# A change to a kernel

A Trainium2 kernel in Tile for eight cores. Each change is traced through the code before it is run; then its result is given, and at the end why.

## The inputs

From the reference program:

~~~python
kernel_name = 'mk_xattn_ffn_d1_seqx_r8_068f8f'
~~~

The reference program's inputs, by name, type and shape, before any split over the cores:

~~~text
x: bfloat16 [8, 128, 512]
ctx_4096: bfloat16 [8, 128, 512]
L0_xattn_Wq: bfloat16 [512, 4096]
L0_xattn_Wk: bfloat16 [512, 512]
L0_xattn_Wv: bfloat16 [512, 512]
L0_xattn_Wo: bfloat16 [4096, 512]
L0_ffn_w_gate: bfloat16 [1376, 512]
L0_ffn_w_up: bfloat16 [1376, 512]
L0_ffn_w_down: bfloat16 [512, 1376]
~~~

## The kernel

This version passes the check below.

~~~python
from concourse import mybir
from concourse.libnrt import PhysicalAddress
from concourse.masks import make_identity
from concourse.replica_groups import get_dma_mask_from_physical, logical_to_physical_core_id
F32 = mybir.dt.float32
BF16 = mybir.dt.bfloat16
U16 = mybir.dt.uint16
I32 = mybir.dt.int32
I16 = mybir.dt.int16
ALU = mybir.AluOpType
ACTF = mybir.ActivationFunctionType
AX = mybir.AxisListType
H = 512
I_ALL = 1376
IS = I_ALL // 8
NCH = 11
ISP = IS + 4
IW = NCH * 128
WGU = 4 * 2 * ISP
WDC = NCH * 64
QMAX = 65535.0
MAGIC = 12582912.0
EPS = 1e-5
ATT_SCALE = 1.0 / (128.0 ** 0.5)
def input_shard_spec():
    ax = ("core_a", "core_b", "hbm")
    return {
        "x": (ax, None, None),
        "ctx_4096": (ax, None, None),
        "L0_ffn_w_gate": (ax, None),
        "L0_ffn_w_up": (ax, None),
        "L0_ffn_w_down": (ax, None),
    }
def kernel(tc, ins, outs):
    nc = tc.nc
    groups = [list(range(8))]
    out = outs[0]
    with (
        tc.sbuf_pool(name="const", bufs=1) as cst,
        tc.sbuf_pool(name="big", bufs=1) as big,
    ):
        wsend = big.tile([128, WGU], BF16, name="wsend")
        wdsend = big.tile([128, WDC], BF16, name="wdsend")
        wall = big.tile([128, 8, WGU], BF16, name="wall")
        wdall = big.tile([128, 8, WDC], BF16, name="wdall")
        rx = [big.tile([n, 9, 1], F32, name=f"rx{i}") for i, n in enumerate((2, 2, 6))]
        osend = [big.tile([128, H // 2], BF16, name=f"osend{i}") for i in range(2)]
        oall = [big.tile([128, 7, H // 2], BF16, name=f"oall{i}") for i in range(2)]
        xt = big.tile([128, H], BF16, name="xt")
        ct = big.tile([128, H], BF16, name="ct")
        wk = big.tile([128, 4, 512], BF16, name="wk")
        wv = big.tile([128, 4, 512], BF16, name="wv")
        wq = [big.tile([128, 4, 1024], BF16, name=f"wq{g}") for g in range(4)]
        wo = [big.tile([128, 8, 512], BF16, name=f"wo{g}") for g in range(4)]
        wgu_n = big.tile([128, 3, 512], BF16, name="wgu_n")
        wd_n = big.tile([128, 704], BF16, name="wd_n")
        wz = big.tile([128, 256], BF16, name="wz")
        nc.vector.memset(wz[:], 0.0)
        nc.vector.memset(wgu_n[:, 2, :], 0.0)
        kview = ins["L0_xattn_Wk"][:, :].rearrange("(c p) n -> p c n", p=128)
        vview = ins["L0_xattn_Wv"][:, :].rearrange("(c p) n -> p c n", p=128)
        qview = ins["L0_xattn_Wq"][:, :].rearrange("(c p) n -> p c n", p=128)
        oview = ins["L0_xattn_Wo"][:, :].rearrange("(h p) n -> p h n", p=128)
        wg_d, wu_d, wd_d = ins["L0_ffn_w_gate"], ins["L0_ffn_w_up"], ins["L0_ffn_w_down"]
        nc.sync.dma_start(out=xt[:], in_=ins["x"][0])
        nc.scalar.dma_start(out=ct[:], in_=ins["ctx_4096"][0])
        nc.sync.dma_start(out=wk[:, :, 0:256], in_=kview[:, :, 0:256])
        nc.scalar.dma_start(out=wk[:, :, 256:512], in_=kview[:, :, 256:512])
        nc.sync.dma_start(out=wq[0][:, :, 0:512], in_=qview[:, :, 0:512])
        nc.sync.dma_start(out=wv[:], in_=vview)
        nc.sync.dma_start(out=wgu_n[:, 0, :], in_=wg_d[0:128, :])
        nc.sync.dma_start(out=wq[0][:, :, 512:1024], in_=qview[:, :, 512:1024])
        nc.sync.dma_start(out=wgu_n[:, 1, :], in_=wu_d[0:128, :])
        for g in range(3):
            for lo in (0, 512):
                nc.sync.dma_start(out=wq[g + 1][:, :, lo:lo + 512],
                                  in_=qview[:, :, (g + 1) * 1024 + lo:(g + 1) * 1024 + lo + 512])
            if g == 0:
                nc.sync.dma_start(out=wgu_n[0:44, 2, :], in_=wg_d[128:IS, :])
                nc.sync.dma_start(out=wgu_n[64:108, 2, :], in_=wu_d[128:IS, :])
            if g == 1:
                nc.sync.dma_start(out=wd_n[0:64, :], in_=wd_d[:, 0:704])
                nc.sync.dma_start(out=wd_n[64:128, :], in_=wd_d[:, I_ALL - 704:I_ALL])
            nc.sync.dma_start(out=wo[g][:], in_=oview[:, g * 8:g * 8 + 8, :])
        nc.sync.dma_start(out=wo[3][:], in_=oview[:, 24:32, :])
        identb = cst.tile([128, 128], BF16, name="identb")
        identf = cst.tile([128, 128], F32, name="identf")
        mask2 = cst.tile([2, 3], F32, name="mask2")
        mask6 = cst.tile([6, 6], F32, name="mask6")
        nhalf = cst.tile([128, 1], F32, name="nhalf")
        make_identity(nc, identb[:])
        make_identity(nc, identf[:])
        nc.gpsimd.memset(nhalf[:], -0.5)
        for r in rx:
            nc.vector.memset(r[:, 8, :], 0.0)
        def ln_stats(src, tag):
            st6 = cst.tile([128, 6], F32, name=f"st6{tag}")
            mv = cst.tile([128, 2], F32, name=f"mv{tag}")
            rstd = cst.tile([128, 1], F32, name=f"rstd{tag}")
            nc.vector.bn_stats(st6[:], src)
            nc.vector.bn_aggr(mv[:], st6[:])
            ve = cst.tile([128, 1], F32, name=f"ve{tag}")
            nc.vector.tensor_scalar(ve[:], mv[:, 1:2], EPS, None, ALU.add)
            nc.gpsimd.tensor_tensor(rstd[:], ve[:], nhalf[:], ALU.pow)
            return mv, rstd
        with tc.manual_schedule(), tc.collective(
            replica_groups=groups,
            sems=11,
            shared_outs=[wall[:], wdall[:], *(r[:, 0:8, :] for r in rx), *(o[:] for o in oall)],
        ) as cc:
            sem_w, sem_d, *sem_x = cc.sems
            sem_o = sem_x[3:9]
            with (
                tc.sbuf_pool(name="att", bufs=2) as att,
                tc.psum_pool(name="pacc", bufs=1) as pacc,
                tc.psum_pool(name="ptr", bufs=2) as ptr,
                tc.psum_pool(name="pmm", bufs=2) as pmm,
                tc.psum_pool(name="psc", bufs=2) as psc,
            ):
                hsT = big.tile([128, 4, 256], BF16, name="hsT")
                def warm_a(n):
                    wp = psc.tile([128, 2, 256], F32, name="ss")
                    for _ in range(n):
                        nc.tensor.matmul(wp[:, 0, :], lhsT=wz[:, 0:128], rhs=wz[:], start=True, stop=True)
                kT = big.tile([128, 4, 256], BF16, name="kT")
                vt = big.tile([128, 2, 512], BF16, name="vt")
                kps = [pmm.tile([128, 512], F32, name="mm") for _ in range(2)]
                def k_proj(t, heads):
                    for kvh in heads:
                        for c in range(4):
                            nc.tensor.matmul(
                                kps[t][:, kvh * 128:(kvh + 1) * 128],
                                lhsT=wk[:, c, kvh * 128:(kvh + 1) * 128],
                                rhs=hsT[:, c, t * 128:(t + 1) * 128], start=c == 0, stop=c == 3)
                warm_a(11)
                tps = ptr.tile([128, 8, 128], BF16, name="tps")
                for c in range(4):
                    nc.tensor.transpose(tps[:, c, :], ct[:, c * 128:(c + 1) * 128], identb[:])
                mv, rstd = ln_stats(xt[:], "a")
                nc.scalar.copy(hsT[:, :, 0:128], tps[:, 0:4, :])
                warm_a(3)
                xn = big.tile([128, H], BF16, name="xn")
                nc.vector.tensor_scalar(xn[:], xt[:], mv[:, 0:1], rstd[:], ALU.subtract, ALU.mult)
                k_proj(0, (0,))
                tps = ptr.tile([128, 8, 128], BF16, name="tps")
                for c in range(4):
                    nc.tensor.transpose(tps[:, c, :], xn[:, c * 128:(c + 1) * 128], identb[:])
                k_proj(0, (1, 2, 3))
                nc.vector.tensor_copy(hsT[:, :, 128:256], tps[:, 0:4, :])
                nc.scalar.copy(kT[:, :, 0:128], kps[0][:].rearrange("p (a b) -> p a b", a=4))
                k_proj(1, range(4))
                nc.scalar.copy(kT[:, :, 128:256], kps[1][:].rearrange("p (a b) -> p a b", a=4))
                nc.vector.memset(mask2[:, 0:1], 1.0 / QMAX)
                nc.vector.tensor_copy(mask2[:, 1:2], identf[0:2, 1:2])
                nc.vector.tensor_copy(mask2[:, 2:3], identf[0:2, 0:1])
                idp = identf[0:6, 0:6].rearrange("p (a b) -> p b a", b=2)
                nc.vector.tensor_copy(mask6[:, 3:6], idp[:, 1, :])
                nc.vector.tensor_tensor(mask6[:, 0:3], idp[:, 0, :], idp[:, 1, :], ALU.add)
                nc.vector.tensor_scalar(mask6[:, 0:3], mask6[:, 0:3], 1.0 / QMAX, None, ALU.mult)
                def v_proj(t, cr=range(4)):
                    if cr[0] == 0:
                        vps[t] = pmm.tile([128, 512], F32, name="mm")
                    for c in cr:
                        nc.tensor.matmul(vps[t][:], lhsT=hsT[:, c, t * 128:(t + 1) * 128],
                                         rhs=wv[:, c, :], start=c == 0, stop=c == 3)
                    if cr[-1] == 3:
                        nc.scalar.copy(vt[:, t, :], vps[t][:])
                vps = {}
                acc = [pacc.tile([128, 512], F32, name=f"acc{hf}")[:, 0:256] for hf in range(2)]
                for hf in range(2):
                    nc.tensor.matmul(acc[hf], lhsT=identb[:], rhs=xt[:, hf * 256:hf * 256 + 256],
                                     start=True, stop=False)
                def q_proj(i, defer=False):
                    qT = att.tile([128, 4, 128], BF16, name="qT", bufs=3)
                    g, b = divmod(i, 2)
                    ps = pmm.tile([128, 512], F32, name="mm")
                    p2 = ptr.tile([128, 8, 128], BF16, name="tps")[:].rearrange("p a b -> p (a b)").bitcast(F32) if i == 1 else ps[:]
                    for j in range(4):
                        hh = b * 4 + j
                        dst = p2 if j > 1 else ps[:]
                        for c in range(4):
                            nc.tensor.matmul(
                                dst[:, j * 128:(j + 1) * 128],
                                lhsT=wq[g][:, c, hh * 128:(hh + 1) * 128],
                                rhs=hsT[:, c, 128:256], start=c == 0, stop=c == 3)
                        if i == 1 and j % 2:
                            nc.vector.tensor_scalar(qT[:, j - 1:j + 1, :].rearrange("p a b -> p (a b)"),
                                                    dst[:, j * 128 - 128:j * 128 + 128], ATT_SCALE, None, ALU.mult)
                            if j == 1:
                                quant_am(1, 0, 4)
                    def evac():
                        if i in (2, 7):
                            nc.vector.tensor_scalar(qT[:].rearrange("p a b -> p (a b)"), ps[:], ATT_SCALE, None, ALU.mult)
                        elif i != 1:
                            nc.scalar.activation(qT[:].rearrange("p a b -> p (a b)"), ps[:], ACTF.Copy, scale=ATT_SCALE)
                    if defer:
                        return qT, evac
                    evac()
                    return qT
                def scores(i, qT, mid=None, half=None, ahalf=None):
                    g = i // 2
                    P = att.tile([128, 4, 256], BF16, name="P", bufs=3)
                    nm = att.tile([128, 4], F32, name="nm", bufs=3)
                    rs = att.tile([128, 4], F32, name="rs", bufs=3)
                    ri = att.tile([128, 4], F32, name="ri", bufs=3)
                    Pn = att.tile([128, 4, 256], BF16, name="Pn", bufs=3)
                    sss = []
                    for b in range(2):
                        ss = psc.tile([128, 2, 256], F32, name="ss")
                        sss.append(ss)
                        for j in range(2):
                            nc.tensor.matmul(ss[:, j, :], lhsT=qT[:, b * 2 + j, :], rhs=kT[:, g, :],
                                             start=True, stop=True)
                        nc.vector.tensor_reduce(nm[:, b * 2:b * 2 + 2], ss[:], AX.X, ALU.max, negate=True)
                        if half and b == 0:
                            half()
                    if mid:
                        mid()
                    for b in range(2):
                        if ahalf and b:
                            ahalf()
                        for j in range(2):
                            h = b * 2 + j
                            nc.scalar.activation(P[:, h, :], sss[b][:, j, :], ACTF.Exp,
                                                 bias=nm[:, h:h + 1], accum_out=rs[:, h:h + 1])
                    def fin(dve=(), act=(), parts=range(2), hook=None):
                        for b in parts:
                            nc.vector.reciprocal(ri[:, b * 2:b * 2 + 2], rs[:, b * 2:b * 2 + 2])
                            if hook and b:
                                hook()
                            for j in range(2):
                                h = b * 2 + j
                                if h in act:
                                    nc.scalar.activation(Pn[:, h, :], P[:, h, :], ACTF.Copy, scale=ri[:, h:h + 1])
                                    continue
                                eng = nc.vector if h in dve else nc.gpsimd
                                eng.tensor_scalar(Pn[:, h, :], P[:, h, :], ri[:, h:h + 1], 1.0,
                                                  ALU.mult, ALU.mult)
                        return Pn
                    return fin
                def flat(ap):
                    return ap.rearrange("p a b -> p (a b)")
                def p_tr(Pn, last=False, flip=0):
                    pT = att.tile([128, 2, 512], BF16, name="pT")
                    tps = ptr.tile([128, 8, 128], BF16, name="tps")
                    tp2 = ptr.tile([128, 8, 128], BF16, name="tps") if last else tps
                    for t in range(2):
                        dst = tp2 if t else tps
                        for j in range(4):
                            nc.tensor.transpose(dst[:, t * 4 + j, :], Pn[:, j, t * 128:(t + 1) * 128], identb[:])
                        if last:
                            (nc.scalar.copy if t ^ flip else nc.vector.tensor_copy)(
                                pT[:, t, :], flat(dst[:, t * 4:t * 4 + 4, :]))
                    if not last:
                        nc.vector.tensor_copy(flat(pT[:]), flat(tps[:]))
                    return pT
                def pv(i, pT, split=False, cp=nc.vector.tensor_copy):
                    g = i // 2
                    oT = att.tile([128, 4, 128], BF16, name="oT")
                    ps = pmm.tile([128, 512], F32, name="mm")
                    if not split:
                        for t in range(2):
                            nc.tensor.matmul(ps[:], lhsT=vt[:, t, g * 128:(g + 1) * 128], rhs=pT[:, t, :],
                                             start=t == 0, stop=t == 1)
                        cp(flat(oT[:]), ps[:])
                        return oT
                    ss = psc.tile([128, 2, 256], F32, name="ss")
                    for hf, dst in enumerate((ps[:, 0:256], ss[:, 0, :])):
                        for t in range(2):
                            nc.tensor.matmul(dst, lhsT=vt[:, t, g * 128:(g + 1) * 128],
                                             rhs=pT[:, t, hf * 256:hf * 256 + 256],
                                             start=t == 0, stop=t == 1)
                        (nc.scalar.copy if hf else nc.vector.tensor_copy)(flat(oT[:, 2 * hf:2 * hf + 2, :]), dst)
                    return oT
                def wo_mm(i, oT, heads=range(4)):
                    g, b = divmod(i, 2)
                    order = [(j, hf) for j in heads for hf in range(2)]
                    if i == 7:
                        order = [(j, hf) for hf in range(2) for j in heads]
                    for j, hf in order:
                        nc.tensor.matmul(acc[hf], lhsT=oT[:, j, :],
                                         rhs=wo[g][:, b * 4 + j, hf * 256:hf * 256 + 256],
                                         start=False, stop=i == 7 and j == 3)
                qw = {}
                def quant_1(k, lo, w):
                    src = (wgu_n[:].rearrange("p a b -> p (a b)") if k < 3 else wd_n[:])[:, lo:lo + w]
                    nb = w // 32
                    am = att.tile([128, nb], F32, name=f"am{k}", bufs=1)
                    sc = att.tile([128, nb], F32, name=f"sc{k}", bufs=1)
                    iv = att.tile([128, nb], F32, name=f"iv{k}", bufs=1)
                    qi = att.tile([128, w], I16, name=f"qi{k}", bufs=1)
                    wf = att.tile([128, w if k < 3 else 848], BF16, name=f"wf{k}", bufs=1)
                    if k == 3:
                        nc.gpsimd.memset(wf[:, 704:848], 0.0)
                        qw["d"] = wf
                        wf = wf[:, 0:704]
                    s3 = src.rearrange("p (n b) -> p n b", b=32)
                    qw[k] = (s3, sc, iv, qi, wf, nb, am)
                def quant_am(k, lo, hi):
                    s3, am = qw[k][0], qw[k][6]
                    nc.vector.tensor_reduce(am[:, lo:hi], s3[:, lo:hi, :], AX.X, ALU.max, apply_absolute_value=True)
                def quant_1b(k):
                    s3, sc, iv, qi, wf, nb, am = qw[k]
                    nc.vector.tensor_scalar(sc[:], am[:], 1.0 / 7.0, 1e-12, ALU.mult, ALU.max)
                def quant_1c(k):
                    s3, sc, iv, qi, wf, nb, am = qw[k]
                    nc.vector.reciprocal(iv[:], sc[:])
                def quant_2(k, eng):
                    s3, sc, iv, qi, wf, nb, _ = qw[k]
                    eng.tensor_tensor(qi[:].rearrange("p (n b) -> p n b", b=32), s3,
                                      iv[:].unsqueeze(2).broadcast_to([128, nb, 32]), ALU.mult)
                def quant_3(k, eng=nc.vector):
                    s3, sc, iv, qi, wf, nb, _ = qw[k]
                    eng.tensor_scalar(qi[:], qi[:], -8.0, 7.0, ALU.max, ALU.min)
                    nc.gpsimd.tensor_tensor(wf[:].rearrange("p (n b) -> p n b", b=32),
                                            qi[:].rearrange("p (n b) -> p n b", b=32),
                                            sc[:].unsqueeze(2).broadcast_to([128, nb, 32]), ALU.mult)
                d4 = wsend[:].rearrange("p (j c u k) -> p c u k j", j=16, c=4, u=2)
                wdp = att.tile([128, 12, 64], BF16, name="wdp", bufs=1)
                def wd_perm(eng):
                    wv4 = wdp[:].rearrange("p k (r j) -> p r k j", j=16)
                    for k0, nk in ((0, 10), (10, 2)):
                        src = qw["d"][:, 16 * k0:16 * k0 + 4 * IS].rearrange("p (r f) -> p r f", f=IS)
                        eng(wv4[:, :, k0:k0 + nk, :],
                            src[:, :, 0:nk * 16].rearrange("p r (k j) -> p r k j", j=16))
                def quant_b(k):
                    wf = qw[k][4]
                    tps = ptr.tile([128, 8, 128], BF16, name="tps")
                    if k < 3:
                        for c in range(4):
                            nc.tensor.transpose(tps[:, c, :], wf[:, c * 128:(c + 1) * 128], identb[:])
                        if k < 2:
                            nc.scalar.copy(d4[:, :, k, 0:8, :],
                                           tps[:, 0:4, :].rearrange("p c (k j) -> p c k j", j=16))
                        else:
                            for u in range(2):
                                nc.scalar.copy(d4[:, :, u, 8:11, :], tps[:, 0:4, u * 64:u * 64 + 48].rearrange(
                                    "p c (k j) -> p c k j", j=16))
                        return
                    tps2 = ptr.tile([128, 8, 128], BF16, name="tps")
                    wdf = wdp[:].rearrange("p k f -> p (k f)")
                    for k in range(NCH):
                        nc.tensor.transpose((tps2 if k > 7 else tps)[:, k % 8, :], wdf[:, k * 64:k * 64 + 128],
                                            identb[:])
                    return tps, tps2
                def wd_evac(tt):
                    d3 = wdsend[:].rearrange("p (k f) -> p k f", k=NCH)
                    for tp, k0, nk in ((tt[0], 0, 8), (tt[1], 8, 3)):
                        for lo in (0, 64):
                            nc.scalar.copy(d3[lo:lo + 64, k0:k0 + nk, :], tp[lo:lo + 64, 0:nk, lo:lo + 64])
                qTs, fin, Pn, oT = {}, {}, {}, None
                qTs[0] = q_proj(0)
                v_proj(0)
                quant_1(0, 0, 512)
                quant_am(0, 0, 16)
                quant_1b(0)
                quant_1c(0)
                quant_2(0, nc.gpsimd)
                quant_3(0, nc.gpsimd)
                fin[0] = scores(0, qTs[0])
                v_proj(1, range(2))
                quant_1(1, 512, 512)
                qTs[1] = q_proj(1)
                quant_am(1, 4, 16)
                v_proj(1, range(2, 4))
                Pn[0] = fin[0](act=(1, 3), dve=(0, 2), hook=lambda: quant_1b(1))
                def q_half():
                    quant_1c(1)
                    quant_2(1, nc.gpsimd)
                def q2():
                    qTs[2] = q_proj(2)
                fin[1] = scores(1, qTs[1], q2, q_half)
                for i in range(4):
                    if i == 0:
                        fin[1](parts=(0,))
                    pT = p_tr(Pn[i])
                    if i == 2:
                        quant_b(1)
                        quant_1(3, 0, 704)
                        quant_am(3, 0, 22)
                        quant_1b(3)
                    if i == 1:
                        quant_1(2, 1024, 512)
                        quant_am(2, 0, 16)
                        quant_1b(2)
                        quant_1c(2)
                    if i == 0:
                        Pn[1] = fin[1](parts=(1,), act=(3,), dve=(2,))
                        qTs[3], q3_evac = q_proj(3, True)
                    else:
                        Pn[i + 1] = fin[i + 1](act=(3,))
                        if i == 1:
                            quant_2(2, nc.gpsimd)
                        if i == 2:
                            quant_3(2)
                            quant_1c(3)
                        if i == 3:
                            quant_3(3)
                    if i == 1:
                        quant_b(0)
                    if oT is not None:
                        wo_mm(i - 1, oT)
                    if i == 3:
                        quant_b(2)
                        inc_g = cc.remote_dma_broadcast_einops(wall[:], wsend[:], remote_sem=sem_w,
                                                               repeat="R p f -> S p R f")
                    if i == 0:
                        def mid0():
                            qTs["o"] = pv(0, pT, cp=nc.scalar.copy)
                            q3_evac()
                        fin[2] = scores(2, qTs[2], mid0)
                        oT = qTs["o"]
                        quant_3(1)
                    else:
                        if i == 1:
                            late = []
                            oT = pv(i, pT, cp=lambda *a: late.append(a))
                        if i == 1:
                            def mid1():
                                qTs[4], qTs["e"] = q_proj(4, True)
                            fin[3] = scores(3, qTs[3], mid1, None, lambda: qTs["e"]())
                        else:
                            def half2():
                                qTs["o"] = pv(i, pT)
                            def mid2():
                                qTs[i + 3], qTs["e"] = q_proj(i + 3, True)
                            fin[i + 2] = scores(i + 2, qTs[i + 2], mid2, half2, lambda: qTs["e"]())
                            oT = qTs["o"]
                        if i == 1:
                            nc.vector.tensor_copy(*late[0])
                    if i == 2:
                        quant_2(3, nc.gpsimd)
                pT = p_tr(Pn[4])
                Pn[5] = fin[5]()
                wo_mm(3, oT)
                fin[6] = scores(6, qTs[6])
                oT = pv(4, pT)
                qTs[7] = q_proj(7)
                pT = p_tr(Pn[5], True)
                Pn[6] = fin[6](act=(1, 3))
                wo_mm(4, oT, range(2))
                fin[7] = scores(7, qTs[7])
                oT5 = pv(5, pT)
                pT = p_tr(Pn[6])
                wo_mm(4, oT, range(2, 4))
                wo_mm(5, oT5, range(2))
                Pn[7] = fin[7](dve=(1, 3), act=(2,))
                wd_perm(nc.gpsimd.tensor_copy)
                oT = pv(6, pT, True)
                wo_mm(5, oT5, range(2, 4))
                pT = p_tr(Pn[7], True, 1)
                wo_mm(6, oT, range(2))
                oT7 = pv(7, pT, True)
                wo_mm(6, oT, range(2, 4))
                wo_mm(7, oT7)
                wd_ps = quant_b(3)
                cc.wait_inc(sem_w, inc_g, acquire=[wall[:]])
                x1 = big.tile([128, H], F32, name="x1")
                xh = big.tile([128, H], BF16, name="xh")
                xj = [big.tile([128, H], BF16, name=f"xj{k}") for k in range(2)]
                st62 = cst.tile([128, 2, 6], F32, name="st62")
                mv = cst.tile([128, 2], F32, name="mvb")
                rstd = cst.tile([128, 1], F32, name="rstdb")
                ve = cst.tile([128, 1], F32, name="veb")
                rm = cst.tile([128, 2], F32, name="rm")
                hsl = [slice(0, 256), slice(256, 512)]
                for hf in range(2):
                    nc.vector.bn_stats(st62[:, hf, :], acc[hf])
                    nc.scalar.copy(xh[:, hsl[hf]], acc[hf])
                nc.vector.bn_aggr(mv[:], st62[:])
                nc.vector.tensor_scalar(ve[:], mv[:, 1:2], EPS, None, ALU.add)
                nc.gpsimd.tensor_tensor(rstd[:], ve[:], nhalf[:], ALU.pow)
                for k, sign in enumerate((1.0, -1.0)):
                    nc.vector.tensor_scalar(xj[k][:], xh[:], sign, -3.0e38, ALU.mult, ALU.max,
                                            accum_out=rm[:, k:k + 1])
                for hf in range(2):
                    nc.scalar.copy(x1[:, hsl[hf]], acc[hf])
                wd_evac(wd_ps)
                st0 = cst.tile([128, 2], F32, name="st0")
                nc.vector.tensor_scalar(st0[:, 0:1], rm[:, 0:1], mv[:, 0:1], rstd[:], ALU.subtract, ALU.mult)
                nc.vector.tensor_scalar(st0[:, 1:2], rm[:, 1:2], mv[:, 0:1], rstd[:], ALU.add, ALU.mult)
                hn = big.tile([128, H], F32, name="hn")
                wm = pmm.tile([128, 512], F32, name="mm")
                for _ in range(5):
                    nc.tensor.matmul(wm[:], lhsT=identb[:], rhs=wv[:, 0, :], start=True, stop=True)
            with (
                tc.sbuf_pool(name="ffn", bufs=1) as ffn,
                tc.psum_pool(name="pgu", bufs=1, reuse_waits="tile") as pgu,
            ):
                ub = [pgu.tile([128, 512], F32, name=f"ub{r}") for r in range(4)]
                gb = [pgu.tile([128, 512], F32, name=f"gb{r}") for r in range(4)]
                wscr = [3]
                def warm(n, w=512):
                    for _ in range(n):
                        nc.tensor.matmul(ub[wscr[0]][:, 0:w], lhsT=identb[:], rhs=wv[:, 0, 0:w], start=True, stop=True)
                def small(n, tag):
                    return ffn.tile([128, n], F32, name=tag)
                class Exch:
                    def __init__(self, k, n):
                        self.k, self.n = k, n
                        i = (2, 0, 2)[k]
                        self.w = 3 if n == 2 else 6
                        self.pt = gb[i][0:n, 384:512]
                        self.pb = gb[i + 1][:, 384 + 8 * k:384 + 8 * k + self.w]
                    def transpose(self, st):
                        nc.tensor.transpose(self.pt, st, identf[:])
                    def send(self):
                        k, n = self.k, self.n
                        loc = ffn.tile([n, 1], F32, name=f"loc{k}")
                        nc.vector.tensor_reduce(loc[:], self.pt, AX.X, ALU.max)
                        inc = cc.remote_dma_broadcast_einops(rx[k][:, 0:8, :], loc[:], remote_sem=sem_x[k],
                                                             repeat="R p f -> S p R f")
                        cc.wait_inc(sem_x[k], inc, acquire=[rx[k][:, 0:8, :]])
                    def gather(self):
                        k, n = self.k, self.n
                        gm = ffn.tile([n, 1], F32, name=f"gm{k}")
                        nc.vector.tensor_reduce(gm[:], rx[k][:].rearrange("p a b -> p (a b)"), AX.X, ALU.max)
                        nc.tensor.matmul(self.pb, lhsT=gm[:].broadcast_to([n, 128]),
                                         rhs=mask2[:] if n == 2 else mask6[:], start=True, stop=True)
                    def params(self, floor, sign=None, neg=False):
                        k = self.k
                        rec, inv, zp = small(1, f"rec{k}"), small(1, f"inv{k}"), small(1, f"zp{k}")
                        zq = ffn.tile([128, 1], U16, name=f"zq{k}")
                        nc.vector.reciprocal(rec[:], self.pb[:, 0:1])
                        nc.vector.scalar_tensor_tensor(zq[:], rec[:], floor, self.pb[:, 1:2], ALU.min, ALU.mult)
                        if sign is None:
                            nc.vector.tensor_scalar(inv[:], rec[:], floor, None, ALU.min)
                        else:
                            nc.vector.tensor_scalar(inv[:], rec[:], floor, sign, ALU.min, ALU.mult)
                        nc.vector.tensor_copy(zp[:], zq[:])
                        if neg:
                            nzp = small(1, f"nzp{k}")
                            nc.vector.tensor_scalar(nzp[:], zq[:], -1.0, None, ALU.mult)
                            return inv, zp, nzp
                        return inv, zp
                dmy = ffn.tile([128, 1], F32, name="dmy")
                nc.scalar.activation(dmy[:], st0[:, 0:1], ACTF.Silu)
                e0 = Exch(0, 2)
                e0.transpose(st0[:])
                e0.send()
                inc_d = cc.remote_dma_broadcast_einops(wdall[:], wdsend[:], remote_sem=sem_d,
                                                       repeat="R p f -> S p R f")
                cc.wait_inc(sem_d, inc_d, acquire=[wdall[:]])
                for o in oall:
                    nc.gpsimd.memset(o[:], 0.0)
                nc.vector.tensor_scalar(hn[:], x1[:], mv[:, 0:1], rstd[:], ALU.subtract, ALU.mult)
                warm(4)
                def hn_tr(c):
                    nc.tensor.transpose(ub[c // 2][:, c % 2 * 128:c % 2 * 128 + 128],
                                        hn[:, c * 128:(c + 1) * 128], identf[:])
                hn_tr(0)
                e0.gather()
                for c in range(1, 4):
                    hn_tr(c)
                warm(3)
                inv0, zp0 = e0.params(1e12)
                hq = ffn.tile([128, 4, 128], U16, name="hq")
                hT = ffn.tile([128, 4, 128], BF16, name="hT")
                nc.vector.tensor_scalar(flat(hq[:, 0:2, :]), ub[0][:, 0:256], inv0[:], zp0[:], ALU.mult, ALU.add)
                nc.scalar.activation(flat(hq[:, 2:4, :]), ub[1][:, 0:256], ACTF.Identity, bias=zp0[:], scale=inv0[:])
                for c in (0, 2):
                    nc.vector.tensor_scalar(flat(hT[:, c:c + 2, :]), flat(hq[:, c:c + 2, :]), zp0[:], None, ALU.subtract)
                s0, hsh, rs0 = small(1, "s0"), small(1, "hsh"), small(1, "rs0")
                FM = small(3, "FM")
                nc.vector.tensor_scalar(s0[:], e0.pb[:, 0:1], 1e-12, None, ALU.max)
                nc.vector.tensor_scalar(hsh[:], s0[:], 0.5, None, ALU.mult)
                nc.vector.reciprocal(rs0[:], s0[:])
                nc.vector.memset(FM[:, 1:2], 1e-12)
                nc.vector.tensor_scalar(FM[:, 0:1], rs0[:], 1e-12, None, ALU.mult)
                nc.vector.tensor_scalar(FM[:, 2:3], rs0[:], 1e-12, None, ALU.mult)
                def wide(dt, tag):
                    return ffn.tile([128, IW], dt, name=tag)
                rg, r2 = small(8, "rg"), small(24, "r2")
                rgv = rg[:].rearrange("p (a b) -> p a b", a=2)
                r2v = r2[:].rearrange("p (a b) -> p a b", a=6)
                nc.gpsimd.memset(r2[:], 0.0)
                ob = wide(BF16, "ob")
                st1, st2 = small(2, "st1"), small(6, "st2")
                th, dg, uf, pp = (wide(F32, t) for t in ("th", "dg", "uf", "pp"))
                gs, ue, pr, po, ju, jv = (wide(BF16, t) for t in ("gs", "ue", "pr", "po", "ju", "jv"))
                qg, qu, sq, q2 = (wide(U16, t) for t in ("qg", "qu", "sq", "q2"))
                oi = wide(I32, "oi")
                bs = [slice(0, 384), slice(384, 768), slice(768, 1152), slice(1152, IW)]
                bw = [384, 384, 384, 256]
                c01 = slice(0, 768)
                cs = bs
                wallf = wall[:].rearrange("p r f -> p (r f)")
                wst = 8 * NCH
                def gu_lhs(k, up, c):
                    q = (2 * c + up) * NCH + k
                    return wallf[:, q:q + 127 * wst + 1:wst]
                def gu_mm(bank, j, up):
                    for k in range(3 * j, min(3 * j + 3, NCH)):
                        o = k % 3 * 128
                        for c in range(4):
                            nc.tensor.matmul(bank[:, o:o + 128], lhsT=gu_lhs(k, up, c), rhs=hT[:, c, :],
                                             start=c == 0, stop=c == 3)
                def fold(junk, src, sl, sign, dst):
                    nc.vector.tensor_scalar(junk[:, sl], src[:, sl], sign, 0.0, ALU.mult, ALU.max, accum_out=dst)
                def g_copy(j):
                    nc.scalar.copy(gs[:, cs[j]], gb[j][:, 0:bw[j]])
                def g_stats(j):
                    fold(ju, gs, cs[j], 1.0, rgv[:, 0, j:j + 1])
                    fold(jv, gs, cs[j], -1.0, rgv[:, 1, j:j + 1])
                def raw_p(j):
                    nc.scalar.activation(pr[:, cs[j]], gb[j][:, 0:bw[j]], ACTF.Silu, scale=s0[:])
                def u_copy(j):
                    nc.scalar.copy(ue[:, cs[j]], ub[j][:, 0:bw[j]])
                def raw_o(j):
                    nc.gpsimd.tensor_tensor(po[:, cs[j]], pr[:, cs[j]], ue[:, cs[j]], ALU.mult)
                for j in range(4):
                    gu_mm(gb[j], j, 0)
                gu_mm(ub[0], 0, 1)
                gu_mm(ub[1], 1, 1)
                def p_fold(j):
                    fold(ju, pr, cs[j], -1.0, r2v[:, 3, j:j + 1])
                def u_fold(j, neg, sl=None):
                    fold(jv if neg else ju, ue, sl or cs[j], -1.0 if neg else 1.0, r2v[:, neg, j:j + 1])
                def o_fold(j, neg, sl):
                    fold(jv if neg else ju, po, sl, -1.0 if neg else 1.0, r2v[:, 4 + neg, j:j + 1])
                g_copy(0)
                raw_p(0)
                g_copy(1)
                raw_p(1)
                g_copy(2)
                g_copy(3)
                raw_p(2)
                u_copy(0)
                raw_p(3)
                u_copy(1)
                g_stats(0)
                p_fold(0)
                g_stats(1)
                p_fold(1)
                g_stats(2)
                g_stats(3)
                nc.vector.tensor_reduce(st1[:], rgv, AX.X, ALU.max)
                e1 = Exch(1, 2)
                e1.transpose(st1[:])
                gu_mm(ub[2], 2, 1)
                gu_mm(ub[3], 3, 1)
                u_copy(2)
                nc.scalar.activation(r2v[:, 2, 0:1], st1[:, 0:1], ACTF.Silu, scale=s0[:])
                u_copy(3)
                nc.scalar.activation(dg[:, 0:1], s0[:], ACTF.Tanh)
                p_fold(2)
                raw_o(0)
                e1.send()
                sg, ig, zp1, nzp1, hs, hbias = (small(1, t) for t in ("sg", "ig", "zp1", "nzp1", "hs", "hbias"))
                zq1 = ffn.tile([128, 1], U16, name="zq1")
                raw_o(1)
                raw_o(2)
                u_fold(0, 0, c01)
                u_fold(0, 1, c01)
                p_fold(3)
                e1.gather()
                warm(7)
                u_fold(2, 0)
                u_fold(2, 1)
                nc.vector.tensor_tensor(sg[:], e1.pb[:, 0:1], FM[:, 0:1], ALU.max)
                nc.gpsimd.tensor_tensor(hs[:], sg[:], hsh[:], ALU.mult)
                raw_o(3)
                u_fold(3, 0)
                nc.vector.reciprocal(ig[:], sg[:])
                u_fold(3, 1)
                nc.vector.tensor_tensor(zq1[:], e1.pb[:, 1:2], ig[:], ALU.mult)
                o_fold(0, 0, cs[0])
                nc.vector.tensor_copy(zp1[:], zq1[:])
                nc.gpsimd.tensor_scalar(nzp1[:], zp1[:], -1.0, None, ALU.mult)
                nc.gpsimd.tensor_tensor(hbias[:], nzp1[:], hs[:], ALU.mult)
                def q_gate(j, eng):
                    if eng is nc.scalar:
                        eng.activation(qg[:, bs[j]], gs[:, bs[j]], ACTF.Identity, bias=zp1[:], scale=ig[:])
                    else:
                        eng.tensor_scalar(qg[:, bs[j]], gs[:, bs[j]], ig[:], zp1[:], ALU.mult, ALU.add)
                def sig(j):
                    nc.scalar.activation(th[:, bs[j]], qg[:, bs[j]], ACTF.Tanh, bias=hbias[:], scale=hs[:])
                def sig_q(j, eng):
                    eng.tensor_scalar(sq[:, bs[j]], th[:, bs[j]], 32768.0, 32768.0, ALU.mult, ALU.add)
                def silu(j):
                    nc.vector.scalar_tensor_tensor(pp[:, bs[j]], qg[:, bs[j]], zp1[:], sq[:, bs[j]],
                                                   ALU.subtract, ALU.mult)
                def dgt(j):
                    nc.scalar.activation(dg[:, bs[j]], qg[:, bs[j]], ACTF.Identity, bias=nzp1[:])
                def pp_pool(j):
                    nc.gpsimd.tensor_tensor(pp[:, bs[j]], dg[:, bs[j]], sq[:, bs[j]], ALU.mult)
                for j in (1, 2):
                    q_gate(j, nc.gpsimd)
                q_gate(0, nc.scalar)
                for j in range(3):
                    sig(j)
                dgt(2)
                sig_q(0, nc.gpsimd)
                o_fold(0, 1, cs[0])
                for neg in range(2):
                    o_fold(1, neg, slice(384, IW))
                nc.vector.tensor_reduce(st2[:], r2v, AX.X, ALU.max)
                q_gate(3, nc.vector)
                sig(3)
                dgt(3)
                e2 = Exch(2, 6)
                e2.transpose(st2[:])
                e2.send()
                sig_q(1, nc.vector)
                silu(0)
                sig_q(2, nc.gpsimd)
                pp_pool(2)
                sig_q(3, nc.gpsimd)
                e2.gather()
                silu(1)
                SI, INV, ZP, NZP = (small(3, t) for t in ("SI", "INV", "ZP", "NZP"))
                ZQ = ffn.tile([128, 3], U16, name="ZQ")
                invp, inv3, hi3 = small(1, "invp"), small(1, "inv3"), small(1, "hi3")
                nc.vector.tensor_tensor(SI[:], e2.pb[:, 0:3], FM[:], ALU.max)
                nc.vector.reciprocal(INV[:], SI[:])
                nc.vector.tensor_tensor(ZQ[:], e2.pb[:, 3:6], INV[:], ALU.mult)
                nc.vector.scalar_tensor_tensor(invp[:], INV[:, 1:2], 2.0 / 65536.0, hs[:], ALU.mult, ALU.mult)
                nc.vector.tensor_copy(ZP[:], ZQ[:])
                pp_pool(3)
                nc.vector.tensor_scalar(NZP[:], ZQ[:], -1.0, None, ALU.mult)
                nc.vector.scalar_tensor_tensor(inv3[:], INV[:, 2:3], SI[:, 1:2], SI[:, 0:1], ALU.mult, ALU.mult)
                invu, zpu, nzpu, zpp, nzp3 = INV[:, 0:1], ZP[:, 0:1], NZP[:, 0:1], ZP[:, 1:2], NZP[:, 2:3]
                for sl in (bs[0], slice(384, 1152), bs[3]):
                    nc.scalar.activation(q2[:, sl], pp[:, sl], ACTF.Identity, bias=zpp, scale=invp[:])
                nc.scalar.activation(dg[:, bs[3]], q2[:, bs[3]], ACTF.Identity, bias=NZP[:, 1:2])
                nc.vector.tensor_scalar(qu[:, bs[0]], ue[:, bs[0]], invu, zpu, ALU.mult, ALU.add)
                nc.vector.tensor_scalar(qu[:, 384:], ue[:, 384:], invu, zpu, ALU.mult, ALU.add)
                nc.vector.tensor_scalar(uf[:, bs[0]], qu[:, bs[0]], nzpu, inv3[:], ALU.add, ALU.mult)
                nc.vector.tensor_scalar(hi3[:], NZP[:, 2:3], QMAX, None, ALU.add)
                for j in (1, 2, 3):
                    nc.gpsimd.tensor_scalar(uf[:, bs[j]], qu[:, bs[j]], nzpu, inv3[:], ALU.add, ALU.mult)
                nc.gpsimd.tensor_tensor(th[:, bs[3]], dg[:, bs[3]], uf[:, bs[3]], ALU.mult)
                nc.gpsimd.tensor_scalar(sq[:, bs[3]], th[:, bs[3]], ZP[:, 2:3], 1.0, ALU.add, ALU.mult)
                nc.tensor.matmul(ub[wscr[0]][0:1, 0:1], lhsT=ZP[:, 0:1], rhs=NZP[:, 0:1], start=True, stop=True)
                warm(7)
                dn = [ub[0][:, 0:256], ub[1][:, 0:256]]
                def down(hf, c):
                    nc.tensor.matmul(dn[hf].rearrange("p (a b) -> p a b", a=4), lhsT=ob[:, c * 128:(c + 1) * 128],
                                     rhs=wdall[:, 4 * hf:4 * hf + 4, c * 64:(c + 1) * 64],
                                     start=c == 0, stop=c == NCH - 1)
                def downs(hf, j):
                    for c in range(*chunks[j]):
                        down(hf, c)
                chunks = [(0, 3), (3, 6), (6, 9), (9, 11)]
                def o_mul(j):
                    nc.vector.scalar_tensor_tensor(oi[:, bs[j]], q2[:, bs[j]], zpp, uf[:, bs[j]],
                                                   ALU.subtract, ALU.mult)
                def o_clip(j, eng):
                    eng.tensor_scalar(ob[:, bs[j]], oi[:, bs[j]], hi3[:], nzp3, ALU.min, ALU.max)
                q3 = ffn.tile([128, 384], U16, name="q3")
                o_mul(0)
                o_mul(1)
                nc.scalar.activation(q3[:], oi[:, bs[1]], ACTF.Identity, bias=ZP[:, 2:3])
                o_clip(0, nc.vector)
                o_mul(2)
                nc.scalar.activation(ob[:, bs[1]], q3[:], ACTF.Identity, bias=nzp3)
                o_clip(2, nc.vector)
                nc.vector.tensor_scalar(ob[:, bs[3]], sq[:, bs[3]], nzp3, None, ALU.add)
                s3 = small(1, "s3")
                for j in range(4):
                    downs(0, j)
                for j in range(4):
                    downs(1, j)
                nc.vector.tensor_scalar(s3[:], SI[:, 2:3], s0[:], None, ALU.mult)
                for hf in range(2):
                    sl = slice(hf * 256, hf * 256 + 256)
                    nc.vector.scalar_tensor_tensor(osend[hf][:], dn[hf], s3[:], x1[:, sl], ALU.mult, ALU.add)
                pieces = [(0, range(1, 3)), (0, range(4, 7)), (0, range(3, 8, 4)),
                          (1, range(1, 3)), (1, range(3, 7)), (1, range(7, 8))]
                ov = out[:, :, :].rearrange("r p f -> p r f")
                for arm in tc.SwitchCoreId([mybir.EngineType.Pool, mybir.EngineType.SP, mybir.EngineType.Activation], n=128):
                    rank = arm.logical % 8
                    cores = [logical_to_physical_core_id(arm.logical - rank + r, arm.node_id_4) for r in range(8)]
                    root = PhysicalAddress.from_phys(cores[0], node_id=arm.node_id_4)
                    masks = [get_dma_mask_from_physical(c, cores[0]) for c in cores]
                    if rank:
                        for k, (hf, rs) in enumerate(pieces):
                            if rank not in rs:
                                continue
                            if rank % 4 == 3:
                                nc.gpsimd.tensor_copy(osend[hf][:, 0:16], osend[hf][:, 0:16])
                            cc.remote_dma(oall[hf][:, rank - 1, :], osend[hf][:], remote_sem=sem_o[k],
                                          pid=root.pnc, routing_id=root.rid, dma_engine_mask=masks[rank])
                    else:
                        nc.scalar.dma_start(out=out[0][:, 0:256], in_=osend[0][:])
                        nc.gpsimd.dma_start(out=out[0][:, 256:512], in_=osend[1][:])
                        for k, (hf, rs) in enumerate(pieces):
                            src = oall[hf][:, rs[0] - 1:rs[-1]:rs.step, :]
                            cc.wait_inc(sem_o[k], sum(masks[r].bit_count() for r in rs), acquire=[src])
                            eng = nc.scalar if k % 2 else nc.sync
                            eng.dma_start(out=ov[:, rs[0]:rs[-1] + 1:rs.step, hf * 256:hf * 256 + 256], in_=src)
~~~

## The check

Each version is built for the chip and then run in the instruction-level simulator with its race detector on. The run must end, and the outputs must be finite and agree with the reference within bounds. A version can fail by a data race, a semaphore race, a deadlock, NaN or inf, wrong values, a read of memory that it has not written, or a refusal by the build. The simulator fills memory that was never written with NaN and refuses most reads of bytes that still belong to an earlier tile. Tile gives a tile its slot at its first write; tiles of one tag take their slots in the order in which the code first writes them, while other ready work may be reordered; a deadlock over slots is found when the kernel is built.

## Change 1, to the kernel above

~~~diff
--- before.py
+++ after.py
@@ -105,11 +105,11 @@
             return mv, rstd
         with tc.manual_schedule(), tc.collective(
             replica_groups=groups,
-            sems=11,
+            sems=7,
             shared_outs=[wall[:], wdall[:], *(r[:, 0:8, :] for r in rx), *(o[:] for o in oall)],
         ) as cc:
             sem_w, sem_d, *sem_x = cc.sems
-            sem_o = sem_x[3:9]
+            sem_o = [sem_w, sem_d, *sem_x[0:2], *sem_x[3:5]]
             with (
                 tc.sbuf_pool(name="att", bufs=2) as att,
                 tc.psum_pool(name="pacc", bufs=1) as pacc,
~~~

### Trace

1. Hunk 1: `sems=11` becomes `sems=7`, so fewer collective semaphores are allocated. Hunk 2: `sem_o = sem_x[3:9]` becomes `[sem_w, sem_d, *sem_x[0:2], *sem_x[3:5]]`. It touches only the semaphores of the final gather into core 0. No buffer, bank, pool tag or shape changes.

2. Count. Seven minus `sem_w` and `sem_d` leaves `sem_x` with five entries, 0..4. `sem_x[0:2]` gives x0, x1; `sem_x[3:5]` gives x3, x4. The list is w, d, x0, x1, x3, x4: six entries for the six `pieces`. The exchanges use `sem_x[k]` with k = 0, 1, 2, all present, and no index is out of range.

3. Mapping. Piece 0 (ranks 1, 2) uses w; piece 1 (4, 5, 6) uses d; piece 2 (3, 7) uses x0; piece 3 (1, 2) uses x1; piece 4 (3..6) uses x3; piece 5 (7) uses x4. Pieces 4 and 5 have semaphores of their own, as before. Four pieces meet a semaphore that already counted a broadcast. x2 is not reused.

4. Values on the second use. On the root, w has received `inc_g` and is waited with `cc.wait_inc(sem_w, inc_g, ...)`. Later comes `cc.wait_inc(sem_o[0], sum(masks...))`. Would the old count satisfy the second wait? That depends on whether `wait_inc` counts beyond what was already awaited. The call takes an increment rather than an absolute value, which fits a running count; its body is left out, and the Trainium skill does not say.

5. Question: can an output increment reach the root before the root has met its first wait on that semaphore? A sender needs `osend`, which needs `dn`, `ob` and `ZP`, hence `e2.gather()`. That waits on x2, whose full count includes the root's own e2 broadcast. So every output increment follows the root's `e2.send()`. The test becomes whether the root's earlier waits precede that send.

6. w: `acquire=[wall[:]]` precedes `gu_mm`, which reads `wallf`. Its banks feed `gs`, `pr`, `ue`, then `r2`, then `st2`, then `e2.transpose(st2[:])` and the send. Ordered by data. x0: `e0.gather()` reads `rx[0]`, then `inv0`, `hT` and `gu_mm`; the same chain closes it.

7. x1: `st2` folds `pr`, `ue` and `po`, scaled by `s0`, so data alone gives no path from `rx[1]`. However, `e1.gather()` begins with a vector `tensor_reduce` of `rx[1]`, and the vector reduce of `st2` stands later on that queue. The Trainium skill says VectorE's queue is strict FIFO, and `tc.manual_schedule()` covers the block. The wait passes before `st2` is reduced. Ordered.

8. d is the least direct: `wdall` is read only by `down`, after `e2.send()`. Could ranks 4..6 raise d on the root while rank 7's `wdsend` is still on its way there? If the wait bound only to the PE reader, yes, and the first wait could be met by the wrong increments.

9. Position of the wait: `cc.wait_inc(sem_d, inc_d, ...)` is its own call after `e0.send()` and before the wait on x1 inside `e1.send()`. If these waits run on one engine, the pass over d precedes the pass over x1, which step 7 puts before `st2` and the root's e2 send. If that engine is Pool, the e2 broadcast also follows if issued there. The engine is not printed. The call for w stands long after its broadcast, which fits an instruction at its written place rather than one attached to a reader.

10. Same root, final phase: pieces 0..5 are waited in order, each on a different semaphore, so no two pieces share one. The two or more ranks in one piece are awaited by their full sum of mask bits. The DMA warning that intermediate counts do not identify which bytes landed is met, because each wait takes the full total and the earlier total was taken fully before any of these increments.

11. Non-root ranks: they get no output increment, because `pid=root.pnc` targets the root only. Their first-phase waits on w, d, x0, x1 see the same increments as before. So likely no hang is added.

12. x2 would be the unsafe choice, since the root may still be waiting on it when a fast rank sends; it is the one left out. Weighing: no certain fault is found. The riskiest item is d, ordered through the separate wait placed before x1's wait and then `e1.gather()` ahead of `st2`. The forecast is a pass, with a semaphore race on d as the main alternative.

Verdict before the run: it passes the check (chance of passing: 62 in 100).

### Result

The version failed with a semaphore race.

~~~text
concourse.bass_interp.WorkerRaceCondition: Worker process crashed during simulation: 1 (exit code 1)
Worker 1 raised bass_rust.SemaphoreRace: core 6 (I-1293) increments semaphore 102:collective_1_88 from 16 to 24 and is ordered neither after PE (I-4871)'s wait for it >= 16 nor after core 0 (I-972) (incremented it to 2), core 4 (I-972) (incremented it to 4), core 5 (I-972) (incremented it to 6), core 7 (I-972) (incremented it to 8), core 1 (I-972) (incremented it to 10), core 6 (I-972) (incremented it to 12), core 2 (I-972) (incremented it to 14), core 3 (I-972) (incremented it to 16), which that wait counted: on hardware it may land first and be what that wait saw instead.
~~~

## Trying a fix

Core 6 raises a semaphore by 8, from 16 to 24, while PE waits for the 16 that eight broadcasts of 2 supplied. Rank 6 sends in pieces 1 and 4. Only piece 1 reuses a broadcast's semaphore: the new `sem_o` gives it `sem_d`. `cc.wait_inc(sem_d, inc_d, acquire=[wdall[:]])` executes nothing by itself, so the wait sits on PE's first reader, `down`, after `e2.send()`. Step 8 asks about this case, and step 9 wrongly sets it aside. Rank 6 needs core 0's e2 broadcast, which orders neither that PE wait nor the eight `wdsend` arrivals before its output. Piece 1 needs a semaphore without an open wait. `sem_w`, x0 and x1 are first waited for ahead of `e2.send()`, so dropping `sem_d` alone and allocating one more suffices.

~~~diff
--- before.py
+++ after.py
@@ -106,9 +106,9 @@
         with tc.manual_schedule(), tc.collective(
             replica_groups=groups,
-            sems=7,
+            sems=8,
             shared_outs=[wall[:], wdall[:], *(r[:, 0:8, :] for r in rx), *(o[:] for o in oall)],
         ) as cc:
             sem_w, sem_d, *sem_x = cc.sems
-            sem_o = [sem_w, sem_d, *sem_x[0:2], *sem_x[3:5]]
+            sem_o = [sem_w, *sem_x[0:2], *sem_x[3:6]]
             with (
                 tc.sbuf_pool(name="att", bufs=2) as att,
~~~

Eight semaphores leave `sem_x` with entries 0 to 5, so `sem_o` is w, x0, x1, x3, x4, x5: six for six pieces. The waits on w, x0 and x1 reach core 0's e2 broadcast through `gu_mm`, the two gathers on VectorE and `st2`, and every sender needs that broadcast. The remaining risk is the padding at the join of the arms, which now also touches the reused w, x0 and x1 on the other cores. That risk looks small. Chance of passing: 87 in 100.

The patched version was refused by the build.

~~~text
(TensorTensor: I-309)Source Kernel "test_kernel:timed_kernel"File "kernel.py",line 310 [ERROR] [NCC_EBIR028] Integer TensorTensor operation mult requires matching dtypes for all operands, got in0=bfloat16 in1=float32 out=int16 - All operands of an integer TensorTensor operation on Pool must have the same dtype. Shift operations are the exception where in1 (shift amount) must be uint32.
~~~

### A second try, on top of the first

The run shows no semaphore race; the build now refuses another place, which neither the change nor the first patch touches. I-309 is a Pool TensorTensor with in0 bfloat16, in1 float32 and out int16. That is `quant_2`: it multiplies `s3`, a view of the BF16 weights, by the F32 `iv` into the I16 `qi`, and each call passes `nc.gpsimd`. The rule asks for one dtype across an integer TensorTensor on Pool. Two more Pool products mix an integer with float: `quant_3` multiplies the I16 `qi` by the F32 `sc` into BF16 `wf`, and `pp_pool` multiplies the F32 `dg` by the U16 `sq`. Whether the rule counts those too is not shown. VectorE already takes mixed dtypes in `silu` and `zq1`, so all three move there with dtypes and values unchanged.

~~~diff
--- before.py
+++ after.py
@@ -308,10 +308,10 @@
                 def quant_2(k, eng):
                     s3, sc, iv, qi, wf, nb, _ = qw[k]
-                    eng.tensor_tensor(qi[:].rearrange("p (n b) -> p n b", b=32), s3,
+                    nc.vector.tensor_tensor(qi[:].rearrange("p (n b) -> p n b", b=32), s3,
                                       iv[:].unsqueeze(2).broadcast_to([128, nb, 32]), ALU.mult)
                 def quant_3(k, eng=nc.vector):
                     s3, sc, iv, qi, wf, nb, _ = qw[k]
                     eng.tensor_scalar(qi[:], qi[:], -8.0, 7.0, ALU.max, ALU.min)
-                    nc.gpsimd.tensor_tensor(wf[:].rearrange("p (n b) -> p n b", b=32),
+                    nc.vector.tensor_tensor(wf[:].rearrange("p (n b) -> p n b", b=32),
                                             qi[:].rearrange("p (n b) -> p n b", b=32),
                                             sc[:].unsqueeze(2).broadcast_to([128, nb, 32]), ALU.mult)
@@ -684,5 +684,5 @@
                     nc.scalar.activation(dg[:, bs[j]], qg[:, bs[j]], ACTF.Identity, bias=nzp1[:])
                 def pp_pool(j):
-                    nc.gpsimd.tensor_tensor(pp[:, bs[j]], dg[:, bs[j]], sq[:, bs[j]], ALU.mult)
+                    nc.vector.tensor_tensor(pp[:, bs[j]], dg[:, bs[j]], sq[:, bs[j]], ALU.mult)
                 for j in (1, 2):
                     q_gate(j, nc.gpsimd)
~~~

No Pool TensorTensor with an integer operand is left. The three products keep their written places, so each dependency still points backwards in the code and no slot or semaphore count changes; the orders that protect w, x0 and x1 stay. Left open are Pool's `tensor_scalar` calls on int16 and uint16, which the message does not name but the build may judge separately, and the join's padding, if the refusal came before the simulation. Chance of passing: 66 in 100.

The patched version passed the check.

The run confirms both patches together in the simulator; the version was not run on a chip. The first cures the race on `sem_d` and gives up one semaphore saved. The second moves three products from Pool to VectorE and has no part in curing the race. No run tested the moves in `quant_3` and `pp_pool` alone. "The run shows no semaphore race" overreads a refusal by the build, which says nothing of races; only the final pass does.

## Why change 1 failed

The deciding rule comes from the tools: `cc.wait_inc` by default only declares a count, and later accesses of the `acquire=` buffer wait for it. An increment that a wait does not count is safe when it is ordered after that wait or after the increments that the wait counted; core 6's push in piece 1 was ordered after neither. Before the change, `sem_x[3:9]` gave the output pushes slots that no broadcast used.

The second rule is in the build's own message: an integer TensorTensor on Pool, shift operations excepted, needs one dtype for all its operands. `quant_2` stands unchanged from the starting version, which passed, and the runs do not explain why it was refused only after the first patch.

On a chip harm is possible, though not run: with one broadcast missing the count is 14, core 6's 8 make 22, and `>= 16` passes while a slice of `wdall` is stale. The Trainium skill's DMA page warns of the same for two transfers sharing a semaphore.

The trace in hindsight. Step 9 went wrong. Step 8 had found the exact pair and answered "yes" if the wait bound only to the PE reader. Step 9 then treated `cc.wait_inc(sem_d, inc_d, ...)` as an instruction "at its written place" and closed on a conditional ("If these waits run on one engine"). The printed call has no blocking argument, so the step 8 suspicion stood. The position of the call for `sem_w` proved nothing.

Step 10's "the earlier total was taken fully before any of these increments" is false for `sem_d`. Its "pieces 0..5 are waited in order" is also wrong: these calls execute nothing either, and each count is awaited by the output DMA that reads its `src`, on the sync or the scalar queue in turn. Step 7's conclusion for `sem_x[1]` holds, because the vector reduce in `e1.gather()` reads `rx[1]` ahead of the `st2` reduce on the same queue. Step 6 likewise holds, through the reads of `wallf` and `rx[0]`. The patched version still reuses those three semaphores and passes. Step 11's "see the same increments as before" leaves out the join, which pads the other cores' counts on the reused semaphores up to core 0's; no run reported a fault from it. Step 12's forecast fell with step 9. The later refusal by the build concerned lines outside the change, which the trace had no reason to examine.

To carry over. When a remote semaphore is reused for a second transfer, find the real accesses of the `acquire=` buffer on the receiver that carry the wait. Show that each such wait precedes the second sender's increment, or that the increments it counts all do. By default the place where `cc.wait_inc` is written holds no engine; it decides which later accesses of the buffer wait.
